# A change to a kernel

A Trainium2 kernel in raw Bass. Each change is traced through the code before it is run; then its result is given, and at the end why.

## The inputs

From the reference program:

~~~python
kernel_name = 'mk_decoder_preln_d2_seqx_r8_99a5a8'
~~~

The reference program's inputs, by name, type and shape:

~~~text
x: float32 [4, 256, 256]
ctx_2048: float32 [4, 256, 256]
itok_BxS_13_99985: int32 [4, 256]
L0_attn_Wqkv: float32 [256, 768]
L0_attn_Wo: float32 [256, 256]
L0_ffn_Wg: float32 [16, 256]
L0_ffn_W1: float32 [16, 176, 256]
L0_ffn_W3: float32 [16, 176, 256]
L0_ffn_W2: float32 [16, 256, 176]
L0_ffn_Ws1: float32 [352, 256]
L0_ffn_Ws3: float32 [352, 256]
L0_ffn_Ws2: float32 [256, 352]
L1_attn_w_qkv: float32 [768, 256]
L1_attn_w_proj: float32 [256, 256]
L1_ffn_w_gate: float32 [1024, 256]
L1_ffn_w_up: float32 [1024, 256]
L1_ffn_w_down: float32 [256, 1024]
L1_ffn_ln_weight: float32 [1024]
~~~

## The kernel

This version passes the check below. Parts that the changes do not touch are left out, as marked.

~~~python
from contextlib import ExitStack
import numpy as np
import concourse.bass as bass
from concourse import mybir
ALU = mybir.AluOpType
ACT = mybir.ActivationFunctionType
AX = mybir.AxisListType
F32 = mybir.dt.float32
F16 = mybir.dt.float16
BF16 = mybir.dt.bfloat16
I32 = mybir.dt.int32
U32 = mybir.dt.uint32
RADD = bass.bass_isa.ReduceOp.add
RMAX = bass.bass_isa.ReduceOp.max
P = 128
B, S, D = 4, 256, 256
T = B * S
KT = D // P
JT = S // P
H, HD = 16, 16
G4 = H // 4
# ... lines 22 to 30 left out
HASH_PAIRS = HASH_TILES // 2
VOCAB = 12500
INNER = 1024
LN_EPS, RMS_EPS = 1e-5, 1e-6
ROUND = 12582912.0
FP8_MAX = 448.0
# ... lines 37 to 42 stand in the diff
MIXED = {it: (MOE_PAIRS * (it - 2), MOE_PAIRS) for it in range(2, 2 + B)}
MIXED[6] = (ALL_MOE, 2 * HASH_PAIRS)
MIXED[7] = (ALL_MOE + 2 * HASH_PAIRS, HASH_PAIRS)
MIXED[8] = (ALL_MOE + 3 * HASH_PAIRS, HASH_PAIRS)
def pair_of(n):
    return ("moe", n // MOE_PAIRS, n % MOE_PAIRS) if n < ALL_MOE else \
# ... lines 49 to 61 left out
def is_limited(it):
    return 2 <= it < 7
# ... lines 64 to 95 left out
C_ID, C_QK, C_KQ, C_COS, C_SIN, C_SELH, C_PAD = 0, P, 2 * P, 3 * P, 3 * P + 32, 3 * P + 64, 3 * P + 80
C_COLS = C_PAD + 12
def constants():
# ... lines 99 to 109 left out
    for row in (0, 16, 64, 80):
        c[row:row + 16, C_SELH:C_SELH + 16] = np.eye(16)
# ... lines 112 to 122 left out
        self.sem, self.per = sem, per
    def at(self, turn, k):
        return turn * self.per + k
def decoder(nc, x, tok, w0, wg, ctxT, w1, w3, w2, tern, lnw, const, ident16, sel0, out):
    ctx = ExitStack()
    with ctx:
        cursor = [-(-nc.sbuf_base // 32) * 32]
        def sb(name, shape, dt, at=None):
            size = int(np.prod(shape[1:])) * {F32: 4, F16: 2, BF16: 2, I32: 4}[dt]
            if at is None:
                at = cursor[0]
                cursor[0] += -(-size // 32) * 32
            t = nc.alloc_sbuf_tensor_at(name, shape, dt, offset=at)
            assert at + size <= nc.sbuf_usable_end, (name, at + size)
            return t
        def sig(name, per=1):
            return Signal(ctx.enter_context(nc.semaphore(name)), per)
        xs = sb("xs", [P, 2 * B, D], F32)
        cst = sb("cst", [P, C_COLS], F32)
        id16 = sb("id16", [P, P], F16)
        idb = sb("idb", [P, P], BF16)
        mask_qk = sb("mask_qk", [P, 4, P], BF16)
        mask_kq = sb("mask_kq", [P, 4, P], BF16)
        selh = sb("selh", [P, H, P], BF16)
        half = sb("half", [P, 11], F32)
        wt_at = cursor[0]
        w0h = sb("w0h", [P, 2080], F16)
        w0l = sb("w0l", [P, 2080], F16)
        c8 = sb("c8", [P, B, KT, D], F16)
        wt = sb("wt", [P, 3, TERN], F16, at=wt_at)
        assert cursor[0] >= wt_at + 3 * TERN * 2
        wt0 = sb("wt0", [P, TERN], F16)
        csw = sb("csw", [P, B, KT, 2], F32)
        ch = sb("ch", [P, B, KT, D], F16)
        cl = sb("cl", [P, B, KT, D], F16)
        wh = [sb(f"w{n}h", [P, W_COLS], F16) for n in (1, 3)]
        wl = [sb(f"w{n}l", [P, W_COLS], F16) for n in (1, 3)]
        w2h = sb("w2h", [P, W_COLS], F16)
        w2l = sb("w2l", [P, W_COLS], F16)
# ... lines 162 to 165 left out
        hh = sb("hh", [P, 2, 512], F16, at=stage_at + 6144)
        hl = sb("hl", [P, 2, 512], F16)
        tstage = sb("tstage", [P, TERN], F32, at=stage_at + 8192)
        absj = sb("absj", [P, 1024], BF16, at=stage_at + 16384)
        sels = sb("sels", [P, MOE_PAD], F16)
        yah = sb("yah", [P, 3, KT, S], F16)
        yal = sb("yal", [P, 3, KT, S], F16)
        qTs, kTs = zip(*[(sb(f"qT{n}", [P, H // 2, S], F16), sb(f"kT{n}", [P, H // 2, S], F16)) for n in range(2)])
        pk0 = sb("pk0", [P, 2, 2, 512], F32)
        pk1e = sb("pk1e", [P, 2, 512], F32)
        qst = sb("qst", [P, JT, H, 64], F16)
        kst = sb("kst", [P, JT, H, 64], F16)
        vts = [sb(f"vt{n}", [P, JT, H, 32], F32) for n in range(2)]
# ... lines 179 to 186 left out
        yTh = sb("yTh", [P, KT, S], F16)
        yTl = sb("yTl", [P, KT, S], F16)
        ra_at = cursor[0]
        rA = sb("rA", [P, 512], F32)
        rB = sb("rB", [P, 512], F32)
        rr_at = cursor[0]
# ... lines 193 to 201 stand in the diff
        am = sb("am", [P, 8], F32)
        sf = sb("sf", [P, 8], F32)
        ri = sb("ri", [P, 8], F32)
        sc = sb("sc", [P, 8], F32)
        sd = sb("sd", [P, 8], F32)
        cmb = sb("cmb", [P, JT, KT, 2], F32)
        qf = sb("qf", [P, JT, D], F32, at=ra_at)
        cf = sb("cf", [P, JT, D], F32, at=rr_at)
        qh = sb("qh", [P, JT, D], F16)
        qq = sb("qq", [P, JT, D], F16)
# ... lines 212 to 226 left out
        ctk = sb("ctk", [P, JT, P], F16)
        cT = sb("cT", [P, T], F16)
# ... lines 229 to 251 left out
        fqT = sb("fqT", [P, 2, 8, P], F16, at=w_at + 32768)
# ... lines 253 to 263 left out
        fyT = sb("fyT", [P, 2, KT, S], F16, at=w_at + 45376)
        cd = sb("cd", [P, E1, KT, D], F32, at=w_at + 55616)
        ps = ctx.enter_context(nc.psum_tensor("ps", [P, 8, 512], F32))
        def bank16(n, dt=F16):
            return ps[:, n, :].bitcast(dt)
        ident = cst[:, C_ID:C_ID + P]
        def slice_of(q):
            n, part = (2, q - 2) if 2 <= q < 2 + B else (q % 2, q // 2 if q < 2 else q // 2 - B // 2)
            cols = slice(part * W_SLICE, (part + 1) * W_SLICE)
# ... lines 273 to 312 left out
        qk_hi = sig("qk_hi", 2)
        v_ok = sig("v_ok", 2)
        qk_st = sig("qk_st", 2)
        st_T = sig("st_T", 4)
        st_a = sig("st_a", 2)
# ... lines 318 to 324 stand in the diff
        s_exp = sig("s_exp", 6)
        p_ok = sig("p_ok", 12)
        pm_ok = sig("pm_ok", 12)
        av_ok = sig("av_ok", 4)
        oT_ok = sig("oT_ok", 2)
# ... lines 330 to 382 left out
        for it in range(ITS):
# ... lines 384 to 393 left out
        for it in range(ITS):
# ... lines 395 to 398 left out
        for it in range(ITS):
# ... lines 400 to 402 left out
        for it in range(ITS - 1):
# ... lines 404 to 407 left out
        def _(sp):
            sp.dma_start(xb[:, 0:1], x_v[:, 0:1]).then_inc(d_x.sem, 16)
            sp.dma_start(cst[:, :], const).then_inc(d_c.sem, 16)
            sp.dma_start(w0s[:, 0:KT * QKV], w0[:, 0:KT * QKV]).then_inc(d_wqkv.sem, 16)
            sp.dma_start(id16[:, :], ident16).then_inc(d_id.sem, 16)
            sp.dma_start(xb[:, 1:B], x_v[:, 1:B]).then_inc(d_rest.sem, 16)
            sp.dma_start(w0s[:, KT * QKV:2048], w0[:, KT * QKV:2048]).then_inc(d_w0.sem, 16)
            sp.dma_start(w0s[:, 2048:2080], wg).then_inc(d_w0.sem, 16)
# ... lines 416 to 434 stand in the diff
            sp.wait_ge(d_out.sem, 16 * B)
        @block.gpsimd
        def _(g):
            def rsqrt_ln(kind, b):
                ln = ln_turn[kind, b]
                g.wait_ge(moments.sem, ln + 1)
                g.tensor_tensor(ve[:, ln % 2, :], mv[:, ln % 2, :, 1], half[:, 8:10], ALU.add).then_inc(veps.sem, 1)
# ... lines 442 to 445 left out
                if by_scalar(kind, b):
                    g.tensor_tensor(nsh[:, ln % 2, :], mv[:, ln % 2, :, 0], half[:, 2:4], ALU.mult)
                g.tensor_tensor(rstd[:, ln % 2, :], ve[:, ln % 2, :], half[:, 0:2], ALU.pow).then_inc(rstd_ok.sem, 1)
                if by_scalar(kind, b):
                    g.wait_ge(rstd_ok.sem, ln + 1)
                    g.tensor_tensor(nmr[:, ln % 2, :], nsh[:, ln % 2, :], rstd[:, ln % 2, :], ALU.mult).then_inc(shift_ok.sem, 1)
            def split_lo(q):
                if q == 6:
                    g.wait_ge(m_ok.sem, 2)
                g.wait_ge(wst_hi.sem, q + 1)
                _, high, low = slice_of(q)
                for a in range(0, W_SLICE, LOW_PIECE):
                    cols = slice(a, a + LOW_PIECE)
                    last = g.tensor_tensor(low[:, cols], stage[:, q % STAGES, cols], high[:, cols], ALU.subtract)
                last.then_inc(wst_lo.sem, 1)
            def limited(it, n):
                for par in range(2):
                    g.wait_ge(p_ok.sem, p_ok.at(it, 2 * n + par + 1))
                    part = pk1[n // 3][:, par, :].rearrange("p (h q) -> p h q", q=P) if n % 3 == 0 else \
                        pk0[:, n % 3 - 1, par, :].rearrange("p (h q) -> p h q", q=S)[:, :, 0:P]
                    g.affine_select(part, part, [[0, 4 if n % 3 == 0 else 2], [1, P]], ALU.is_ge, 0.0, base=0,
# ... lines 467 to 472 left out
            def ternary(n):
# ... lines 474 to 476 left out
                if n == 0:
                    g.tensor_scalar(wms[:, 0:1], wsc[:, 0:1], 1.0 / (QKV * D), 1e-5, ALU.mult, ALU.max)
                    stepped(g.tensor_scalar(wms[:, 1:2], aall[:, 2:3], 1.0 / (D * D), 1e-5, ALU.mult, ALU.max))
                else:
                    stepped(g.tensor_scalar(wms[:, n + 1:n + 2], wsc[:, 0:1], 1.0 / (INNER * D), 1e-5, ALU.mult, ALU.max))
                ks = slice(0, 2) if n == 0 else slice(n + 1, n + 2)
                g.tensor_tensor(winv[:, ks], wms[:, ks], half[:, 2:2 + ks.stop - ks.start], ALU.pow).then_inc(t_scale.sem, 1)
# ... lines 484 to 486 left out
                for a, z, k in parts:
                    last = g.tensor_scalar(w[:, a:z], w[:, a:z], winv[:, k:k + 1], ROUND, ALU.mult, ALU.add)
# ... lines 489 to 493 left out
                g.tensor_scalar(wt0[:, :] if n == 0 else wt[:, n - 1, :], w, -ROUND, 1.0, ALU.add, ALU.mult).then_inc(tern_q.sem, 1)
            def products(t, c):
# ... lines 496 to 501 left out
                g.tensor_tensor(fw[:, j, c * 512:(c + 1) * 512], fh[:, j, c * 512:(c + 1) * 512],
                                lnwb[:, c * 512:(c + 1) * 512], ALU.mult).then_inc(f_w.sem, 1)
            def inverse_root(t):
                j = t % 2
                g.wait_ge(f_sq.sem, t + 1)
                stepped(g.tensor_tensor(sse[:, j:j + 1], ssq[:, j:j + 1], half[:, 10:11], ALU.add))
                g.tensor_tensor(rms[:, j:j + 1], sse[:, j:j + 1], half[:, 0:1], ALU.pow).then_inc(f_p.sem, 1)
# ... lines 509 to 512 left out
            def low_parts(it, j):
                g.wait_ge(qk_hi.sem, qk_hi.at(it, j + 1))
                q = rr[:, j, 0:D].rearrange("p (h c) -> p h c", h=H)
                k = rr[:, j, D:2 * D].rearrange("p (h c) -> p h c", h=H)
                g.tensor_tensor(qst[:, j, :, 2 * HD:3 * HD], q, qst[:, j, :, 0:HD], ALU.subtract)
                g.tensor_tensor(kst[:, j, :, HD:2 * HD], k, kst[:, j, :, 0:HD], ALU.subtract).then_inc(qk_st.sem, 1)
            def cleared():
                g.memset(half[:, 0:2], -0.5)
                g.memset(half[:, 2:8], -1.0)
                g.memset(half[:, 8:10], LN_EPS)
                g.memset(half[:, 10:11], RMS_EPS)
# ... lines 524 to 532 stand in the diff
                    g.memset(vt[:, :, :, HD:HD + 1], 1.0).then_inc(k_pool.sem, 1)
            def context_maximum():
                g.wait_ge(c_amax.sem, 1)
                g.partition_all_reduce(cam2[:, :], cam[:, :], P, RMAX).then_inc(c_all.sem, 1)
            def context_split():
                g.wait_ge(c_hi.sem, 1)
                for b in range(B):
                    last = g.tensor_tensor(cl[:, b, :, :], cs[:, b, :, :], ch[:, b, :, :], ALU.subtract)
# ... lines 541 to 644 left out
        def _(pe):
            def turn32(src, ready, value, bank=7):
                pe.wait_ge(ready, value)
                for kt in range(KT):
                    for j in range(JT):
                        mm = pe.transpose(ps[:, bank, kt * S + j * P:kt * S + (j + 1) * P],
                                          src[:, j, kt * P:(kt + 1) * P], ident)
                mm.then_inc(fT.sem, 1)
            def awake(bank, count):
                for _ in range(count):
                    pe.matmul(ps[:, bank, :], idb[:, :], selh[:, 0:4, :], start=True, stop=True, skip_group_check=True)
            def awake_first(bank, count):
                pe.wait_ge(k_pool.sem, 1)
                for _ in range(count):
                    pe.matmul(ps[:, bank, 0:2 * P], ctk[:, 0, :], ctk[:, :, :], start=True, stop=True, skip_group_check=True)
            def turn16(src, ready, value, bank=7):
                pe.wait_ge(ready.sem, value)
                for kt in range(KT):
                    for j in range(JT):
                        mm = pe.transpose(bank16(bank)[:, kt * S + j * P:kt * S + (j + 1) * P],
# ... lines 665 to 672 left out
            def unit(n):
                first = 8 * (n // 3)
                return ([first + 2 * i for i in range(4)], P) if n % 3 == 0 else \
                       ([first + 4 * (n % 3 - 1) + 2 * i for i in range(2)], S)
            def stack(it, u):
# ... lines 678 to 686 left out
                src = (qst, kst)[u % 2]
                for pair in range(4):
                    for j in range(JT):
                        h = 8 * (u // 2) + 2 * pair
                        mm = pe.transpose(bank16(6 + u % 2)[:, pair * S + j * P:pair * S + (j + 1) * P],
                                          src[:, j, h:h + 2, :].rearrange("p h c -> p (h c)"), id16[:, :])
                mm.then_inc(st_T.sem, 1)
            def scores_max(it, n):
                if it == ITS:
                    return
                qT, kT = qTs[it % 2], kTs[it % 2]
# ... lines 698 to 703 left out
                if is_mixed(it - 1):
                    if n == 0:
                        pe.wait_ge(p_ok.sem, p_ok.at(it - 1, 12))
                    else:
                        pe.wait_ge(mx_ok.sem, mx_ok.at(it, 2 * n))
                elif n >= 3:
                    pe.wait_ge(mx_ok.sem, mx_ok.at(it, 2 * (n - 3) + 2))
# ... lines 711 to 714 left out
                tiles, width = unit(n)
                qt = 0 if n % 3 == 0 else 1
                first = max_bank(it, n)
                for par in range(2):
                    bank = ps[:, first + par, :].rearrange("p (h k) -> p h k", k=width)
                    pe.matmul(bank[:, :, width - P:width], idb[:, :], mask_qk[:, 0:len(tiles), :],
                              start=True, stop=False, skip_group_check=True)
                for i, h in enumerate(tiles):
                    for par in range(2):
                        r = 64 * par
                        mm = pe.matmul(ps[:, first + par, i * width:(i + 1) * width],
                                       qT[r:r + 48, h // 2, qt * P:(qt + 1) * P], kT[r:r + 48, h // 2, 0:width],
                                       start=False, stop=True, skip_group_check=True)
                mm.then_inc(s_max.sem, 1)
            def awake_for_output(it):
                pe.wait_ge(o_ok.sem, o_ok.at(it, 1))
                awake(1, 7)
            def awake_for_maxima(it, count):
# ... lines 733 to 750 stand in the diff
                    pe.wait_ge(f_lo.sem, f_turn["tail", B - 2] + 1)
                tiles, width = unit(n)
                kt, q0 = (1, P) if n % 3 == 0 else (0, 0)
                first = exp_bank(it, n)
                for par in range(2):
                    if is_limited(it):
                        break
                    bank = ps[:, first + par, :].rearrange("p (h q) -> p h q", q=width)
# ... lines 759 to 774 stand in the diff
                at = (grp % 2) * S
                ready = 6 * (grp // 2) + 4 + 2 * (grp % 2)
                if is_limited(it):
                    pe.wait_ge(pm_ok.sem, pm_ok.at(it - 2, ready))
                else:
# ... lines 780 to 786 left out
                for c in range(4):
                    pe.matmul(ps[32 * c:32 * c + 32, 0, at:at + S], vt[:, 0, 4 * grp + c, :],
                              pk0[:, grp % 2, c % 2, (c // 2) * S:(c // 2 + 1) * S],
                              start=True, stop=False, tile_position=(0, 32 * c), skip_group_check=True)
                for c in range(4):
                    i = 2 * (grp % 2) + c // 2
                    mm = pe.matmul(ps[32 * c:32 * c + 32, 0, at + P:at + S], vt[:, 1, 4 * grp + c, :],
                                   pk1[grp // 2][:, c % 2, i * P:(i + 1) * P],
                                   start=False, stop=True, tile_position=(0, 32 * c), skip_group_check=True)
                mm.then_inc(av_ok.sem, 1)
            def back(it, h):
# ... lines 798 to 802 left out
                for grp in range(2):
                    for j in range(JT):
                        mm = pe.transpose(ps[:, back_bank(it), grp * S + j * P:grp * S + (j + 1) * P],
                                          oTs[:, grp, j * P:(j + 1) * P], ident)
# ... lines 807 to 844 left out
            def router_turned(it):
                pe.wait_ge(ctk_ok.sem, it)
                if not is_mixed(it):
                    pe.wait_ge(mx_ok.sem, mx_ok.at(it + 1, 12))
                for j in range(JT):
                    mm = pe.transpose(bank16(0)[:, j * P:(j + 1) * P], ctk[:, j, :], id16[:, :])
# ... lines 851 to 888 left out
            def first_product(n, which, bank, ready):
                kind, b, p = pair_of(n)
                s = slot_of(kind, b)
                for par in range(tiles_of(n)):
                    for m, (a, c) in enumerate(((0, 0), (0, 1), (1, 0))):
                        for kt in range(KT):
                            w = (wh, wl)[a][which][:, kt * MOE_PAD + (2 * p + par) * P:kt * MOE_PAD + (2 * p + par + 1) * P] \
                                if kind == "moe" else (ch, cl)[a][:, p, kt, par * P:(par + 1) * P]
                            mm = pe.matmul(ps[:, bank, par * S:(par + 1) * S], w, (yah, yal)[c][:, s, kt, :],
                                           start=(m == 0 and kt == 0), stop=(m == 2 and kt == KT - 1))
                mm.then_inc(ready.sem, 1)
            def spread(n):
# ... lines 901 to 904 left out
                for par in range(tiles_of(n)):
                    mm = pe.matmul(ps[:, gate_bank(n), par * S:(par + 1) * S],
                                   sels[:, (2 * p + par) * P:(2 * p + par + 1) * P],
                                   cT[:, b * S:(b + 1) * S], start=True, stop=True)
                mm.then_inc(e_c.sem, 1)
            def down(n):
                kind, b, p = pair_of(n)
                last = tiles_of(n) - 1
                if kind == "moe":
# ... lines 914 to 916 left out
                    bank, first, final = 1, p == 0, n + 1 == pairs_upto(kind, b)
                    terms = [(hh[:, n % 2], w2h), (hh[:, n % 2], w2l), (hl[:, n % 2], w2h)]
                else:
# ... lines 920 to 922 left out
                    bank, first, final = gate_bank(n), True, True
                    terms = [(hs[:, n % 3], None)]
                for par in range(last + 1):
                    for j in range(JT):
                        for m, (inner, w) in enumerate(terms):
                            w = cd[:, p, par, :] if w is None else w[:, (2 * p + par) * D:(2 * p + par + 1) * D]
                            mm = pe.matmul(ps[:, bank, j * D:(j + 1) * D],
                                           inner[:, par * S + j * P:par * S + (j + 1) * P], w,
                                           start=(first and par == 0 and j == 0 and m == 0),
                                           stop=(final and par == last and m + 1 == len(terms)),
                                           skip_group_check=True)
# ... lines 934 to 940 left out
            def outs(it, k):
                first, count = MIXED.get(it, (0, 0))
                if k < count:
                    spread(first + k)
                if 0 < k <= count and (k < MOE_PAIRS or not is_mixture(it)):
                    down(first + k - 1)
# ... lines 947 to 970 left out
            def rounded_turned(b):
# ... lines 972 to 976 left out
                for kt in range(KT):
                    for j in range(JT):
                        mm = pe.transpose(bank16(bank)[:, kt * S + j * P:kt * S + (j + 1) * P],
                                          qh[:, j, kt * P:(kt + 1) * P], id16[:, :])
                mm.then_inc(fr_T.sem, 1)
            def inner_turned(t):
# ... lines 983 to 986 left out
                for c in range(8):
                    if c % 4 == 0:
                        pe.wait_ge(f_q.sem, f_q.at(t, c // 4 + 1))
                    mm = pe.transpose(ps[:, FFN_TURN + c // 4, (c % 4) * P:(c % 4 + 1) * P],
                                      ff[:, t % 2, c * P:(c + 1) * P], ident)
# ... lines 992 to 1265 left out
        def _(act):
            first_cols = KT * QKV
            def first_weights_high(part):
                cols = (slice(0, first_cols), slice(first_cols, 2080))[part]
                act.wait_ge((d_wqkv, d_w0)[part].sem, (16, 32)[part])
                act.activation(w0h[:, cols], w0s[:, cols], ACT.Copy).then_inc(w0_hi.sem, 1)
            def masks_made():
                act.wait_ge(d_c.sem, 16)
                act.activation(idb[:, :], ident, ACT.Copy)
                act.activation(mask_qk[:, :, :], cst[:, None, C_QK:C_QK + P].to_broadcast([P, 4, P]), ACT.Copy)
                act.activation(mask_kq[:, :, :], cst[:, None, C_KQ:C_KQ + P].to_broadcast([P, 4, P]), ACT.Copy)
                act.activation(selh[:, :, :], cst[:, C_SELH:C_SELH + H, None].to_broadcast([P, H, P]),
                               ACT.Copy).then_inc(k_const.sem, 1)
            def context_high():
                act.wait_ge(d_ctx.sem, 16)
                act.activation(ch[:, :, :, :], cs[:, :, :, :], ACT.Copy).then_inc(c_hi.sem, 1)
            def normed(kind, b):
                ln = ln_turn[kind, b]
                dst = y if kind == "head" else yr
# ... lines 1285 to 1291 left out
                for j in range(JT):
                    last = act.activation(dst[:, j, :], xs[:, 2 * (b % B) + j, :], ACT.Identity,
                                          scale=rstd[:, ln % 2, j:j + 1], bias=nmr[:, ln % 2, j:j + 1])
                last.then_inc(ya_ok.sem, 1)
            def split_hi(kind, b, dst, bank=7):
                act.wait_ge(fT.sem, f_turn[kind, b] + 1)
                act.activation(dst, ps[:, bank, :].rearrange("p (k t) -> p k t", k=KT), ACT.Copy).then_inc(f_hi.sem, 1)
            def output_high(it):
                split_hi("output", it, yTh[:, :, :])
            def rounded_rows(kind, b):
                src, dst, ready = {"head": (y, qh, hq_ok), "output": (o, qq, q_ok), "ffn": (y, qh, fr_ok)}[kind]
# ... lines 1303 to 1307 left out
                for j in range(JT):
                    last = act.activation(qf[:, j, :], src[:, j, :], ACT.Copy, scale=sc[:, j:j + 1], bias=ROUND)
                last.then_inc(r_q.sem, 1)
                act.wait_ge(r_q.sem, r_turn[kind, b] + 1)
                act.activation(dst[:, :, :], qf[:, :, :], ACT.Copy, bias=-ROUND).then_inc(ready.sem, 1)
            def quantised(kind, b, bank=7):
                act.wait_ge(q_T.sem, q_turn[kind, b] + 1)
                act.activation(yTh[:, :, :], bank16(bank)[:, 0:KT * S].rearrange("p (k t) -> p k t", k=KT),
                               ACT.Copy).then_inc(q_ev.sem, 1)
# ... lines 1317 to 1323 left out
            def stacks(it, j):
# ... lines 1325 to 1329 left out
                q = rr[:, j, 0:D].rearrange("p (h c) -> p h c", h=H)
                k = rr[:, j, D:2 * D].rearrange("p (h c) -> p h c", h=H)
                act.activation(vts[it % 2][:, j, :, 0:HD], ps[:, 7, 0:D].rearrange("p (h c) -> p h c", h=H), ACT.Copy,
                               scale=1.0 if it < B else scalh[:, it % 2, j:j + 1]).then_inc(v_ok.sem, 1)
                for slot in range(2):
                    act.activation(qst[:, j, :, slot * HD:(slot + 1) * HD], q, ACT.Copy)
                    last = act.activation(kst[:, j, :, 2 * slot * HD:(2 * slot + 1) * HD], k, ACT.Copy)
                last.then_inc(qk_hi.sem, 1)
            def turned_queries(it, u):
# ... lines 1339 to 1341 left out
                act.activation(qTs[it % 2][:, 4 * u:4 * u + 4, :], bank16(6)[:, :].rearrange("p (a t) -> p a t", a=4),
                               ACT.Copy).then_inc(st_a.sem, 1)
            def turned_keys(it, u):
                if it == ITS:
                    return
                act.wait_ge(st_T.sem, st_T.at(it, 2 * u + 2))
                act.activation(kTs[it % 2][:, 4 * u:4 * u + 4, :], bank16(7)[:, :].rearrange("p (a t) -> p a t", a=4),
                               ACT.Copy).then_inc(st_d.sem, 1)
# ... lines 1350 to 1363 stand in the diff
                    act.wait_ge(av_ok.sem, av_ok.at(it, n - 3))
                for par in range(2):
                    dst = pk1[n // 3][:, par, :] if n % 3 == 0 else pk0[:, n % 3 - 1, par, :]
                    act.activation(dst, ps[:, exp_bank(it, n) + par, :], ACT.Exp,
                                   scale=float(HD) ** -0.5).then_inc(p_ok.sem, 1)
# ... lines 1369 to 1376 left out
            def router_turned(b):
                act.wait_ge(cw_T.sem, b + 1)
                act.activation(cT[:, b * S:(b + 1) * S], bank16(0)[:, 0:S], ACT.Copy).then_inc(cw_ok.sem, 1)
            def slices(q):
# ... lines 1381 to 1384 left out
                act.activation(slice_of(q)[1], stage[:, q % STAGES, :], ACT.Copy).then_inc(wst_hi.sem, 1)
# ... lines 1386 to 1399 left out
            def inner_high(n):
# ... lines 1401 to 1404 left out
                act.activation(hh[:, n % 2, 0:w], hs[:, n % 3, 0:w], ACT.Copy).then_inc(e_hi.sem, 1)
            def sil(it, k):
                first, count = MIXED.get(it, (0, 0))
                if k and is_mixture(it):
                    inner_high(first + k - 1)
                if k < count:
                    silu_of(first + k)
# ... lines 1412 to 1414 left out
            def rounded_turned(b):
                act.wait_ge(fr_T.sem, b + 1)
                act.activation(fyT[:, b % 2, :, :], bank16(rounded_bank(b))[:, 0:KT * S].rearrange("p (k t) -> p k t", k=KT),
                               ACT.Copy).then_inc(fr_ev.sem, 1)
            def silu(t, c):
# ... lines 1420 to 1422 left out
                act.activation(fs[:, j, c * 512:(c + 1) * 512], ps[:, ffn_banks(t, c)[0], :], ACT.Silu,
                               scale=gg[:, b % 2, 0, j:j + 1]).then_inc(f_sil.sem, 1)
            def squares(t):
                j = t % 2
                act.wait_ge(f_h.sem, f_h.at(t, 2))
                act.activation(fsq[:, j, :], fh[:, j, :], ACT.Square, scale=float(INNER) ** -0.5,
                               accum_out=ssq[:, j:j + 1]).then_inc(f_sq.sem, 1)
            def rounded(t):
# ... lines 1431 to 1434 left out
                for c in range(2):
                    act.activation(ff[:, j, c * 512:(c + 1) * 512], fw[:, j, c * 512:(c + 1) * 512], ACT.Copy,
                                   scale=gd[:, j:j + 1], bias=ROUND).then_inc(f_q.sem, 1)
            def down(t):
                for c in range(2):
                    act.wait_ge(f_qT.sem, f_qT.at(t, c + 1))
                    act.activation(fqT[:, t % 2, 4 * c:4 * c + 4, :],
                                   ps[:, FFN_TURN + c, :].rearrange("p (c t) -> p c t", c=4),
                                   ACT.Copy, bias=-ROUND).then_inc(f_ev.sem, 1)
# ... lines 1444 to 1494 left out
            def phase_b0(it):
# ... lines 1496 to 1499 left out
                sil(it, 8)
                quantised("context", it)
                if it == 0:
                    slices(7)
                    slices(8)
# ... lines 1505 to 1511 stand in the diff
                    normed("head", it + 2)
                if it == 3:
                    magnitudes(1)
                sil(it, 11)
                sil(it, 12)
            def phase_b1(it):
                b = it - B
                sil(it, 7)
                rounded_rows("output", b)
                quantised("output", b, turn_bank(it))
                sil(it, 8)
                sil(it, 9)
# ... lines 1524 to 1530 stand in the diff
                experts_hi("hash", b, turn_bank(it))
                if b < 2:
                    magnitudes(b + 2)
                sil(it, 11)
                sil(it, 12)
            first_weights_high(0)
            normed("head", 0)
            first_turn(0)
            masks_made()
            first_weights_high(1)
            context_high()
            stacks(0, 0)
            stacks(0, 1)
# ... lines 1544 to 1550 stand in the diff
                phase_a(it)
                phase_b0(it)
            for it in range(B, ITS - 1):
                phase_a(it)
                phase_b1(it)
            last = ITS - 1
# ... lines 1557 to 1625 left out
        def _(dve):
# ... lines 1627 to 1631 left out
            TT, TS = dve.tensor_tensor, dve.tensor_scalar
            def to_e4m3(out16, src, e, m):
                for part in range(3):
                    link(to_e4m3_part(out16, src, e, m, part))
                return to_e4m3_part(out16, src, e, m, 3)
            def to_e4m3_part(out16, src, e, m, part):
                if part == 0:
                    return TS(e.bitcast(U32), src.bitcast(U32), 0x7F800000, None, ALU.bitwise_and)
                if part == 1:
                    return TS(m, e, FP8_LEAST, FP8_ROUND, ALU.max, ALU.mult)
                if part == 2:
                    return TT(e, src, m, ALU.add)
                return TT(out16, e, m, ALU.subtract)
# ... lines 1645 to 1655 left out
            def normalised(kind, b, dst=y, own=True):
                ln = ln_turn[kind, b]
                dve.wait_ge(rstd_ok.sem, ln + 1)
                if dst is y:
# ... lines 1660 to 1664 left out
                for j in range(JT):
                    last = TS(dst[:, j, :], tile_of(b % B, j), mv[:, ln % 2, j, 0:1], rstd[:, ln % 2, j:j + 1],
                              ALU.subtract, ALU.mult)
# ... lines 1668 to 1672 left out
            def constants_made():
                dve.wait_ge(d_c.sem, 16)
                dve.tensor_copy(gm[:, :, 4:12], cst[:, None, C_PAD:C_PAD + 8].to_broadcast([P, JT, 8]))
                dve.tensor_copy(mk[:, :, 16:20], cst[:, None, C_PAD:C_PAD + 4].to_broadcast([P, JT, 4]))
            def token_experts():
# ... lines 1678 to 1684 left out
                TT(toh[:, :, :], tge[:, :, 0:E1], tge[:, :, 1:E1 + 1], ALU.subtract).then_inc(t_ok.sem, 1)
            def first_weights_low(part):
                a, z = ((0, KT * QKV), (KT * QKV, 2080))[part]
                dve.wait_ge(w0_hi.sem, part + 1)
                TT(w0l[:, a:z], w0s[:, a:z], w0h[:, a:z], ALU.subtract).then_inc(w0_lo.sem, 1)
# ... lines 1690 to 1696 left out
            def context_scaled():
                dve.wait_ge(c_all.sem, 1)
                link(TS(cam[:, :], cam2[:, :], 1e-6, None, ALU.max))
                TS(csw[:, :, :, :].rearrange("p e k n -> p (e k n)"), cam[:, :], 1.0 / FP8_MAX, None, ALU.mult)
                link(dve.reciprocal(cri[:, :], cam[:, :]))
                link(TS(cam2[:, :], cri[:, :], FP8_MAX, None, ALU.mult))
                link(TT(blocks(cq), blocks(cs), cam2[:, :, None].to_broadcast([P, 16, P]), ALU.mult))
            def context_rounded(part):
                last = to_e4m3_part(flat(c8), flat(cq), flat(ce), flat(cm), part)
                if part < 3:
# ... lines 1707 to 1709 left out
            def split_lo(kind, b, dst, high, bank=7):
                dve.wait_ge(f_hi.sem, f_turn[kind, b] + 1)
                TT(dst, ps[:, bank, :].rearrange("p (k t) -> p k t", k=KT), high, ALU.subtract).then_inc(f_lo.sem, 1)
# ... lines 1713 to 1715 left out
            def int8(kind, b, src, scales):
# ... lines 1717 to 1721 left out
                TS(sd[:, 0:2], sf[:, 0:2], 1.0 / 127.0, None, ALU.mult)
                link(dve.reciprocal(ri[:, 0:2], sf[:, 0:2]))
                for worth, w in scales:
                    TS(worth, sd[:, 0:2], wms[:, w:w + 1], None, ALU.mult)
                TS(sc[:, 0:2], ri[:, 0:2], 127.0, None, ALU.mult).then_inc(r_sc.sem, 1)
            def low_parts(it, j):
# ... lines 1728 to 1730 left out
                q = rr[:, j, 0:D].rearrange("p (h c) -> p h c", h=H)
                k = rr[:, j, D:2 * D].rearrange("p (h c) -> p h c", h=H)
                TT(qst[:, j, :, 2 * HD:3 * HD], q, qst[:, j, :, 0:HD], ALU.subtract)
                TT(kst[:, j, :, HD:2 * HD], k, kst[:, j, :, 0:HD], ALU.subtract).then_inc(qk_st.sem, 1)
            def maximum(it, n):
                if it == ITS:
                    return
                dve.wait_ge(s_max.sem, s_max.at(it, n + 1))
# ... lines 1739 to 1754 stand in the diff
                dve.wait_ge(oo_ps.sem, oo_ps.at(it, h + 1))
                heads = ps[:, back_bank(it), :].rearrange("p (g j h c) -> p g j h c", g=2, j=JT, h=4)
                for j in range(JT):
                    last = dve.reciprocal(rc[:, j, :, :], heads[:, :, j, :, HD])
                link(last)
                for j in range(JT):
                    last = TT(o[:, j, P * h:P * h + P].rearrange("p (g h c) -> p g h c", g=2, h=4), heads[:, :, j, :, 0:HD],
                              rc[:, j, :, :, None].to_broadcast([P, 2, 4, HD]), ALU.mult)
# ... lines 1763 to 1774 left out
            def queries_keys(it, j):
# ... lines 1776 to 1778 left out
                if it < B:
                    qk = ps[:, 6, :].rearrange("p (h c) -> p h c", c=HD)
                    cosb = cst[:, None, C_COS + HD * j:C_COS + HD * (j + 1)].to_broadcast([P, 2 * H, HD])
                    TT(rA[:, :].rearrange("p (h c) -> p h c", c=HD), qk, cosb, ALU.mult)
                    pairs = lambda t: t.rearrange("p (h c two) -> p h c two", c=HD // 2, two=2)
                    for s_ in range(2):
                        sinb = cst[:, C_SIN + HD * j:C_SIN + HD * (j + 1)].rearrange("p (c two) -> p c two", two=2)[:, None, :, s_]
                        last = TT(pairs(rB[:, :])[:, :, :, s_], pairs(ps[:, 6, :])[:, :, :, 1 - s_],
                                  sinb.to_broadcast([P, 2 * H, HD // 2]), ALU.mult)
                    link(last)
                    TT(rr[:, j, :], rA[:, :], rB[:, :], ALU.add).then_inc(rope_ok.sem, 1)
                else:
                    TS(rr[:, j, :], ps[:, 6, :], scalh[:, it % 2, j:j + 1], None, ALU.mult).then_inc(rope_ok.sem, 1)
                dve.wait_ge(rope_ok.sem, rope_ok.at(it, j + 1))
            def router_scores(b):
# ... lines 1794 to 1796 left out
                TT(lgt[:, :, :], lg, lnm[:, :, None].to_broadcast([P, JT, E0]), ALU.add).then_inc(lg_d.sem, 1)
            def router_groups(b):
# ... lines 1799 to 1801 left out
                link(TT(prob[:, :, :], lex[:, :, :], lrc[:, :, None].to_broadcast([P, JT, E0]), ALU.mult))
# ... lines 1803 to 1810 left out
                link(TT(gs[:, :, :], gm[:, :, 0:4], gr[:, :, 0:4], ALU.is_gt))
                link(TS(gs1[:, :, :], gs[:, :, :], -1.0, None, ALU.add))
            def router_experts(b):
                for j in range(JT):
                    last = TT(cw[:, j, :].rearrange("p (g e) -> p g e", g=4), prob[:, j, :].rearrange("p (g e) -> p g e", g=4),
                              gs[:, j, :, None].to_broadcast([P, 4, 4]), ALU.mult)
                link(last)
                for j in range(JT):
                    last = TT(mk[:, j, 0:E0].rearrange("p (g e) -> p g e", g=4), cw[:, j, :].rearrange("p (g e) -> p g e", g=4),
                              gs1[:, j, :, None].to_broadcast([P, 4, 4]), ALU.add)
# ... lines 1821 to 1828 left out
                link(TT(cw[:, :, :], mk[:, :, 0:E0], mr[:, :, 0:E0], ALU.subtract))
                link(dve.tensor_copy(ctk[:, :, 0:E0], cw[:, :, :]))
                TT(ctk[:, :, E0:2 * E0], cw[:, :, :], ctk[:, :, 0:E0], ALU.subtract).then_inc(ctk_ok.sem, 1)
            def times_up(n):
# ... lines 1833 to 1836 left out
                TT(hs[:, n % 3, 0:w], hs[:, n % 3, 0:w], ps[:, up_bank(n), 0:w], ALU.mult).then_inc(e_hb.sem, 1)
            def times_share(n):
# ... lines 1839 to 1841 left out
                TT(hs[:, n % 3, 0:w], hs[:, n % 3, 0:w], ps[:, gate_bank(n), 0:w], ALU.mult).then_inc(e_hc.sem, 1)
            def inner_low(n):
                dve.wait_ge(e_hi.sem, n + 1)
                w = tiles_of(n) * S
                TT(hl[:, n % 2, 0:w], hs[:, n % 3, 0:w], hh[:, n % 2, 0:w], ALU.subtract).then_inc(e_lo.sem, 1)
            def own_added(n):
# ... lines 1848 to 1854 left out
                for j in range(JT):
                    last = dve.scalar_tensor_tensor(tile_of(b, j), ps[:, gate_bank(n), j * D:(j + 1) * D],
                                                    toh[:, 2 * b + j, p:p + 1], tile_of(b, j), ALU.mult, ALU.add)
                last.then_inc(e_add.sem, 1)
                dve.wait_ge(e_add.sem, turn + 1)
            def hb(it, k):
                first, count = MIXED.get(it, (0, 0))
                if k and is_mixture(it) and not (k == 8 and it < B):
                    inner_low(first + k - 1)
                if k < count:
                    times_up(first + k)
# ... lines 1866 to 1868 left out
            def own(it, k):
                first, count = MIXED.get(it, (0, 0))
                if first >= ALL_MOE and 0 < k <= count:
                    own_added(first + k - 1)
            def experts_added(b):
                dve.wait_ge(e_dn.sem, pairs_upto("moe", b))
                TT(xj(b), xj(b), ps[:, 1, :].rearrange("p (j d) -> p j d", j=JT), ALU.add).then_inc(xm_ok.sem, 1)
# ... lines 1876 to 1889 left out
            def inner(t, c):
# ... lines 1891 to 1895 left out
                dve.scalar_tensor_tensor(fh[:, j, cols], ps[:, ffn_banks(t, c)[1], :], gg[:, b % 2, 1, j:j + 1],
                                         fs[:, j, cols], ALU.mult, ALU.mult).then_inc(f_h.sem, 1)
# ... lines 1898 to 1901 left out
            def rounded(t):
# ... lines 1903 to 1905 left out
                link(TS(gb[:, one], ga[:, one], rms[:, one], 1e-5, ALU.mult, ALU.max))
                TS(gf[:, one], gb[:, one], wms[:, 4:5], 1.0 / 127.0, ALU.mult, ALU.mult)
# ... lines 1908 to 1910 left out
                TS(gd[:, one], gc[:, one], 127.0, rms[:, one], ALU.mult, ALU.mult).then_inc(f_g.sem, 1)
            def added(t):
                b, j = divmod(t, 2)
                dve.wait_ge(f_dn.sem, t + 1)
                dve.scalar_tensor_tensor(tile_of(b, j), ps[:, ffn_out_bank(t), 0:D], gf[:, j:j + 1], tile_of(b, j),
                                         ALU.mult, ALU.add).then_inc(f_add.sem, 1)
# ... lines 1917 to 1986 left out
            def phase_b0(it):
# ... lines 1988 to 2005 left out
                maximum(it + 1, 4)
                context_factors(it)
                if b:
                    router_experts(b - 1)
                hb(it, 9)
# ... lines 2011 to 2017 stand in the diff
                context_added(it)
# ... lines 2019 to 2024 stand in the diff
                hb(it, 7)
                maximum(it + 1, 2)
                hc(it, 7)
                own(it, 7)
                maximum(it + 1, 3)
# ... lines 2030 to 2033 left out
                hc(it, 8)
                own(it, 8)
                if b == 0:
                    router_experts(it - 1)
                hb(it, 9)
# ... lines 2039 to 2050 stand in the diff
                dve.wait_ge(att_ok.sem, b + 1)
                TT(xj(b), xj(b), ps[:, 6, :].rearrange("p (j d) -> p j d", j=JT), ALU.add).then_inc(x_ok.sem, 1)
                dve.wait_ge(x_ok.sem, 2 * b + 1)
            def context_quantised(b):
                dve.wait_ge(y_ok.sem, y_turn["context", b] + 1)
                if b == B - 1:
# ... lines 2057 to 2059 left out
                TS(sd[:, 0:4], sf[:, 0:4], 1.0 / FP8_MAX, None, ALU.mult)
                link(dve.reciprocal(ri[:, 0:4], sf[:, 0:4]))
                link(TS(sc[:, 0:4], ri[:, 0:4], FP8_MAX, None, ALU.mult))
                link(TT(four(cf), four(y), sc[:, 0:4, None].to_broadcast([P, 4, P]), ALU.mult))
                to_e4m3(qq[:, :, :].rearrange("p j d -> p (j d)"), cf[:, :, :].rearrange("p j d -> p (j d)"),
                        rA[:, :], rB[:, :]).then_inc(q_ok.sem, 1)
            def context_factors(b):
                for j in range(JT):
                    last = TT(cmb[:, j, :, :], sd[:, 2 * j:2 * j + 2, None].to_broadcast([P, KT, 2]), csw[:, b, :, :], ALU.mult)
                link(last)
            def context_added(b):
                dve.wait_ge(xa_ok.sem, b + 1)
                scaled = rr[:, :, :].rearrange("p j (k n c) -> p (j k n) c", k=KT, n=2)
                link(TT(scaled, ps[:, 6:8, :].rearrange("p j (k n c) -> p (j k n) c", k=KT, n=2),
                        cmb[:, :, :, :].rearrange("p j k n -> p (j k n)")[:, :, None].to_broadcast([P, 8, P]), ALU.mult))
                link(TT(xj(b), xj(b), rr[:, :, 0:D], ALU.add))
                TT(xj(b), xj(b), rr[:, :, D:2 * D], ALU.add).then_inc(x_ok.sem, 1)
# ... lines 2077 to 2080 left out
            def ternary_added(it):
                b = it - B
                dve.wait_ge(att_ok.sem, it + 1)
                for j in range(JT):
                    last = dve.scalar_tensor_tensor(tile_of(b, j), ps[:, out_bank(it), j * D:(j + 1) * D], scal[:, j:j + 1],
                                                    tile_of(b, j), ALU.mult, ALU.add)
# ... lines 2087 to 2102 left out
            maxima_low(0)
# ... lines 2104 to 2214 left out
~~~

## The check

Each version is built for the chip and then run in the instruction-level simulator with its race detector on. The run must end, and the outputs must be finite and agree with the reference within bounds. A version can fail by a data race, a semaphore race, a deadlock, NaN or inf, wrong values, a read of memory that it has not written, or a refusal by the build. The simulator fills memory that was never written with NaN and refuses most reads of bytes that still belong to an earlier tile. The race detector takes semaphore waits and drains, with what follows from them, as order. Queue order serves between TensorE's matmuls and transposes, except in the row-tile case below; on another engine it does not order a compute instruction's write after an earlier compute instruction's read, whatever the distance. It also counts as data races, when nothing orders them, two engines on one PSUM bank and 32-partition quadrant, reads included; two matmuls from different row tiles of one tiling mode into one bank and quadrant; and two Pool instructions in which different Q7 cores both read or both write the same 16 partitions, the cores being counted from each operand's start partition. A wait on an engine's compute instruction covers its earlier compute instructions. Most reads of SBUF or PSUM bytes last written under another tensor's name are refused, padding included.

## Change 1, to the kernel above

~~~diff
--- before.py
+++ after.py
@@ -37,6 +37,7 @@
 FP8_LEAST = 2.0 ** -6
 FP8_ROUND = 1.5 * 2.0 ** 20
 MASKED = -1e30
+M_UNIT = 64.0
 MAX_BANKS = (2, 4, 0)
 ITS = 2 * B
 ALL_MOE = B * MOE_PAIRS
@@ -193,9 +194,9 @@
         rr = sb("rr", [P, JT, 512], F32)
         pk1o = sb("pk1o", [P, 2, 512], F32)
         pk1 = (pk1e, pk1o)
-        nmx = sb("nmx", [P, JT, H], F32)
-        mtok = sb("mtok", [P, JT, 2, 64], BF16)
-        mT = sb("mT", [P, S], BF16)
+        nmx = sb("nmx", [P, JT, 2, H // 2], F32)
+        mh = sb("mh", [P, S], F16)
+        ml = sb("ml", [P, S], F16)
         oTs = sb("oTs", [P, 2, S], F32)
         rc = sb("rc", [P, 2, JT, 4], F32)
         o = sb("o", [P, JT, D], F32)
@@ -318,7 +319,7 @@
         st_d = sig("st_d", 2)
         s_max = sig("s_max", 6)
         mx_ok = sig("mx_ok", 12)
-        m_hi = sig("m_hi")
+        d_m = sig("d_m", 64)
         m_lo = sig("m_lo")
         m_T = sig("m_T")
         m_ok = sig("m_ok")
@@ -416,19 +417,32 @@
             sp.dma_start(cs[:, :, :, :], ctxT).then_inc(d_ctx.sem, 16)
             sp.dma_start(tki[:, :], tok).then_inc(d_sel.sem, 16)
             sp.dma_start(sels[:, :], sel0).then_inc(d_sel.sem, 16)
+            def maxima_rows(it):
+                for half, row in ((mh, 48), (ml, 49)):
+                    sp.wait_ge(*((m_ok.sem, m_ok.at(it, 1)) if row == 48 else (m_lo.sem, m_lo.at(it, 1))))
+                    for par in range(2):
+                        r = 64 * par + row
+                        sp.dma_start(qTs[it % 2][r:r + 1, :, :],
+                                     half[8 * par:8 * par + 8, :]).then_inc(d_m.sem, 16)
             sp.wait_ge(w0_lo.sem, 2)
             for q in range(W_SLICES):
+                if q in (3, 9):
+                    maxima_rows(q // 9)
                 if q >= STAGES:
                     sp.wait_ge(wst_lo.sem, q - STAGES + 1)
                 sp.dma_start(stage[:, q % STAGES, :], slice_of(q)[0]).then_inc(d_wst[q % STAGES].sem, 16)
+            maxima_rows(2)
             sp.wait_ge(wst_lo.sem, W_SLICES)
             for n in range(4):
                 if n:
+                    maxima_rows(n + 2)
                     sp.wait_ge(tern_q.sem, n)
                 sp.dma_start(tstage[:, :], tern[:, n * TERN:(n + 1) * TERN]).then_inc(d_ts.sem, 16)
+            maxima_rows(6)
             sp.wait_ge(xm_ok.sem, B)
             sp.dma_start(cd[:, :, :, :], ctxT).then_inc(d_cd.sem, 16)
             sp.dma_start(lnwb[:, :], lnw[None, :].to_broadcast([P, INNER])).then_inc(d_lnw.sem, 16)
+            maxima_rows(7)
             with sp.Fori(0, B) as b:
                 sp.wait_ge(f_add.sem, 2 * b + 2)
                 sp.dma_start(out_v[:, bass.ds(b, 1)], xb[:, bass.ds(b, 1)]).then_inc(d_out.sem, 16)
@@ -524,9 +538,9 @@
                 for vt in vts:
                     g.memset(vt[:, :, :, :], 0.0)
                 g.memset(qst[:, :, :, 48:64], 0.0)
-                g.memset(kst[:, :, :, 48:64], 0.0)
+                g.memset(kst[:, :, :, 48:50], M_UNIT)
+                g.memset(kst[:, :, :, 50:64], 0.0)
                 g.memset(asum[:, :], 0.0)
-                g.memset(mtok[:, :, :, :], 0.0)
                 g.memset(ctk[:, :, :], 1.0).then_inc(k_pool.sem, 1)
                 g.wait_ge(k_pool.sem, 1)
                 for vt in vts:
@@ -733,18 +747,17 @@
                 pe.wait_ge(mx_ok.sem, mx_ok.at(it, 8))
                 awake(2, count)
             def maxima_turned(it):
-                pe.wait_ge(m_lo.sem, m_lo.at(it, 1))
+                pe.wait_ge(mx_ok.sem, mx_ok.at(it, 12))
                 if 2 <= it <= B + 1:
                     pe.wait_ge(cw_ok.sem, it - 1)
                 for j in range(JT):
-                    mm = pe.transpose(bank16(0, BF16)[:, j * P:(j + 1) * P],
-                                      mtok[:, j, :, :].rearrange("p a c -> p (a c)"), idb[:, :])
+                    mm = pe.transpose(ps[0:H, 0, j * P:(j + 1) * P], nmx[:, j, :, :].rearrange("p r a -> p (r a)"), ident)
                 mm.then_inc(m_T.sem, 1)
             def scores_exp(it, n):
                 qT, kT = qTs[it % 2], kTs[it % 2]
                 back_by = 1 if is_mixed(it) and it < ITS - 1 else 2
                 if n == 0:
-                    pe.wait_ge(m_ok.sem, m_ok.at(it, 1))
+                    pe.wait_ge(d_m.sem, d_m.at(it, 64))
                 if n >= back_by:
                     pe.wait_ge(p_ok.sem, p_ok.at(it, 2 * (n - back_by) + 2))
                 elif it == ITS - 1 and n == 1:
@@ -759,16 +772,11 @@
                     pe.matmul(bank[:, :, 0:P], idb[:, :], mask_kq[:, 0:len(tiles), :],
                               start=True, stop=False, skip_group_check=True)
                 for i, h in enumerate(tiles):
-                    for part in range(2):
-                        for par in range(2):
-                            r = 64 * par
-                            dst = ps[:, first + par, i * width:(i + 1) * width]
-                            if part == 0:
-                                pe.matmul(dst, selh[r:r + 48, h + par, :], mT[r:r + 48, q0:S],
-                                          start=(is_limited(it) and i == 0), stop=False, skip_group_check=True)
-                            else:
-                                mm = pe.matmul(dst, kT[r:r + 48, h // 2, kt * P:(kt + 1) * P],
-                                               qT[r:r + 48, h // 2, q0:S], start=False, stop=True, skip_group_check=True)
+                    for par in range(2):
+                        r = 64 * par
+                        mm = pe.matmul(ps[:, first + par, i * width:(i + 1) * width],
+                                       kT[r:r + 50, h // 2, kt * P:(kt + 1) * P], qT[r:r + 50, h // 2, q0:S],
+                                       start=(is_limited(it) and i == 0), stop=True, skip_group_check=True)
                 mm.then_inc(s_exp.sem, 1)
             def values(it, grp):
                 vt = vts[it % 2]
@@ -1350,14 +1358,11 @@
             def turned(it, h):
                 act.wait_ge(av_ok.sem, av_ok.at(it, 2 * h + 2))
                 act.activation(oTs[:, :, :], ps[:, 0, :].rearrange("p (g t) -> p g t", g=2), ACT.Copy).then_inc(oT_ok.sem, 1)
-            def maxima_high(it):
-                act.wait_ge(mx_ok.sem, mx_ok.at(it, 12))
-                for j in range(JT):
-                    last = act.activation(mtok[:, j, :, 0:H], nmx[:, j, None, :].to_broadcast([P, 2, H]), ACT.Copy)
-                last.then_inc(m_hi.sem, 1)
             def maxima_turned(it):
                 act.wait_ge(m_T.sem, m_T.at(it, 1))
-                act.activation(mT[:, :], bank16(0, BF16)[:, 0:S], ACT.Copy).then_inc(m_ok.sem, 1)
+                if it:
+                    act.wait_ge(d_m.sem, d_m.at(it - 1, 64))
+                act.activation(mh[0:H, :], ps[0:H, 0, 0:S], ACT.Copy, scale=1.0 / M_UNIT).then_inc(m_ok.sem, 1)
             def exponentials(it, n):
                 act.wait_ge(s_exp.sem, s_exp.at(it, n + 1))
                 if n > 3:
@@ -1505,7 +1510,6 @@
                 sil(it, 9)
                 if it:
                     router_turned(it - 1)
-                maxima_high(it + 1)
                 sil(it, 10)
                 maxima_turned(it + 1)
                 if it < 2:
@@ -1524,7 +1528,6 @@
                 if b == 0:
                     router_turned(it - 1)
                 if it + 1 < ITS:
-                    maxima_high(it + 1)
                     maxima_turned(it + 1)
                 sil(it, 10)
                 normed("tail", b)
@@ -1544,7 +1547,6 @@
             for u in range(2):
                 turned_queries(0, u)
                 turned_keys(0, u)
-            maxima_high(0)
             maxima_turned(0)
             normed("head", 1)
             for it in range(B):
@@ -1739,16 +1741,17 @@
                 first = 8 * (n // 3) + (4 * (n % 3 - 1) if n % 3 else 0)
                 heads, width = (4, P) if n % 3 == 0 else (2, S)
                 for par in range(2):
-                    dve.tensor_reduce(nmx[:, int(n % 3 > 0), first + par:first + 2 * heads:2],
+                    dve.tensor_reduce(nmx[:, int(n % 3 > 0), par, first // 2:first // 2 + heads],
                                       ps[:, max_bank(it, n) + par, :].rearrange("p (h k) -> p h k", k=width),
                                       AX.X, ALU.max, negate=True).then_inc(mx_ok.sem, 1)
             def maxima_low(it):
                 if it == ITS:
                     return
-                dve.wait_ge(m_hi.sem, m_hi.at(it, 1))
-                for j in range(JT):
-                    last = TT(mtok[:, j, :, H:2 * H], nmx[:, j, None, :].to_broadcast([P, 2, H]), mtok[:, j, :, 0:H], ALU.subtract)
-                last.then_inc(m_lo.sem, 1)
+                dve.wait_ge(m_ok.sem, m_ok.at(it, 1))
+                if it:
+                    dve.wait_ge(d_m.sem, d_m.at(it - 1, 64))
+                dve.scalar_tensor_tensor(ml[0:H, :], ps[0:H, 0, 0:S], 1.0 / M_UNIT, mh[0:H, :],
+                                         ALU.mult, ALU.subtract).then_inc(m_lo.sem, 1)
             def normal(it, h):
                 if it > B:
                     dve.wait_ge(r_q.sem, r_turn["output", it - 1 - B] + 1)
@@ -2011,7 +2014,6 @@
                 hc(it, 9)
                 maximum(it + 1, 5)
                 own(it, 9)
-                maxima_low(it + 1)
                 if b < B - 2:
                     first_norm(b + 2)
                 hb(it, 10)
@@ -2019,6 +2021,7 @@
                 hc(it, 10)
                 own(it, 10)
                 ending(it)
+                maxima_low(it + 1)
             def phase_b1(it):
                 b = it - B
                 output_rounded(it)
@@ -2039,12 +2042,12 @@
                 maximum(it + 1, 5)
                 hc(it, 9)
                 own(it, 9)
-                maxima_low(it + 1)
                 hb(it, 10)
                 hc(it, 10)
                 experts_lo("hash", b, turn_bank(it))
                 own(it, 10)
                 ending(it)
+                maxima_low(it + 1)
             def output_low(it):
                 split_lo("output", it, yTl[:, :, :], yTh[:, :, :])
             def output_added(b):
~~~

### Trace

**Step 1. Hunks in order.**
- `M_UNIT = 64.0` is added.
- `nmx` becomes `[P, JT, 2, 8]` F32. `mtok` and `mT` give way to `mh` and `ml`, both `[P, 256]` F16.
- Semaphore `m_hi` becomes `d_m`, with 64 per turn.
- SP gains `maxima_rows(it)` for it = 0..7: four DMAs each into rows 48, 49, 112 and 113 of `qTs[it % 2]`.
- Pool sets `kst` columns 48:50 to 64 and drops the `mtok` memset.
- PE `maxima_turned` waits `mx_ok` and transposes fp32 `nmx` into 16 partitions of bank 0.
- `scores_exp` waits `d_m` and uses K = 50 without the `selh` matmul.
- ACT loses `maxima_high`, and its `maxima_turned` writes `mh`.
- DVE `maximum` stores by parity. `maxima_low` reads PSUM, writes `ml`, and moves behind `ending(it)`.

**Step 2. Space.** Old: `mtok` 2·2·64·2 = 512 bytes, `mT` 512. New: `mh` 512, `ml` 512. `nmx` stays at 128. No later address moves.

**Step 3. Head mapping.** `maximum` n=0 has first 0 and 4 heads: parity par goes to slots 0..3, heads par, par+2, par+4, par+6. n=1 has first 4, since 4*(1-1)=0 plus 8*0 gives 0; corrected: first is 0 in query tile 1, slots 0..1. n=2 has first 4, slots 2..3. n=3 has first 8, slots 4..7. n=5 has first 12, slots 6..7. Slot is therefore h//2. Every slot of both tiles is written: tile 0 by n = 0, 3, tile 1 by n = 1, 2, 4, 5. The rearrangement `p r a -> p (r a)` puts head h at row 8*par + h//2. The DMA sends `half[8 * par:8 * par + 8, :]` to `[r, 0..7, :]`, and the matmul reads `qT[r:r + 50, h // 2, ...]` at r = 64*par. These agree.

**Step 4. Value.** `qst` columns 48:64 are zero and `kst` 48:50 are 64, so `kTs` rows 48 and 49 are 64 after `turned_keys`, which copies all 128 partitions. ACT writes `kst` slots 0 and 2 (columns 0..15, 32..47), and the low parts write 16..31, so the constants survive. The product adds 64·(mh+ml), about -max. `ml` may be an fp16 subnormal, with a step near 2^-24; times 64 that is about 4e-6. The same shift applies to all keys of one query, so it cancels in the softmax. The causal diagonal is unmasked, so no maximum is -1e30.

**Step 5. PSUM flags.** In limited turns the i=0 matmul has start=True and clears the bank's bits. i=1.. are start=False on clear columns, so they overwrite, as the Trainium skill's PSUM page states. In other turns the mask matmul starts the group, and columns outside the mask have clear bits. Parity 0 and 1 use different banks, so the row tiles at 0 and 64 do not meet.

**Step 6. Operands.** The fp32 transpose takes `[128, 16]` with `ident` to `ps[0:16, 0, 128 cols]`, which is legal. `scalar_tensor_tensor` has one PSUM input and one SBUF input, both at partition 0. The output is fp16 in SBUF. The DMA goes SBUF to SBUF with 8 × 256 elements into one row. Dim 0 carries the partition on both sides and later dims stay inside the row. The destination is `[1, 8, 256]` against source `[8, 256]`: would the builder refuse unequal ranks? The counts are 2048 each; no printed line decides it. It stays as a risk.

**Step 7. Counts.** `d_m.at(it, 64)` is 64 at turn 0, 256 at turn 3, 512 at turn 7. Each turn has 2·2 DMAs of 16 = 64. Could turn it+1's increments fill turn it's wait? `maxima_rows(it+1)` waits `m_ok` for it+1, and ACT made that after `act.wait_ge(d_m.sem, d_m.at(it - 1, 64))`, read with its own turn. No mixing.

**Step 8. Reuse of mh and ml.** ACT overwrites `mh` only after the earlier turn's 64, which includes the DMAs of `ml`, themselves behind `m_lo`. So DVE's read of `mh` is over too. DVE has the same wait before writing `ml`. Rows 0:16 alone are read, and all are written.

**Step 9. nmx.** PE reads it after `mx_ok.at(it, 12)`, covering the earlier reductions. The next turn's `maximum` follows `maxima_low(it)`, which waits `m_ok` ← `m_T` ← the transposes. Moving the call behind `ending(it)` still leaves it before the next phase. Ordered.

**Step 10. qTs.** The row DMA waits `m_ok(it)`, which covers ACT's earlier `turned_queries(it)`; `scores_max` reads only r:r+48. `turned_queries(it+2)` overwrites the rows: ACT has by then waited `d_m(it)` in `maxima_turned(it+1)` and each `s_exp(it)`. PE reads rows 48, 49 only after `d_m`.

**Step 11. Bank 0.** After `m_ok` DVE now also reads it, late, behind `ending`. PE work after `scores_exp(it, 0)` is ordered by `d_m` ← `m_lo`. Does any expert or output product write bank 0 between `maxima_turned` and `scores_exp`? Printed banks are 1 for MoE sums and 6 and 7 for what `output_added` and `context_added` read. `gate_bank`, `up_bank` and `out_bank` are left out. Not decided here.

**Step 12. SP order.** Slice 3 waits for `m_ok(0)`; ACT's printed prologue has no `slices` before `maxima_turned(0)`. Before slice 9, turn 1 is needed: ACT does `slices(7)`, `slices(8)`, then `maxima_turned(1)`, and no later slice lies between. Pool's `m_ok >= 2` at q == 6 needs `d_m` 64, already issued. The base reached `m_ok` 2 through `m_lo(1)`; now it goes through `mx_ok.at(1, 12)`, and only `own(0, 9)`, empty, lay between, so coverage is kept. Ternary n=1 follows rows 3 (made in phase 2), while `magnitudes(1)` is in phase 3. n=2 and n=3 follow rows 4 and 5, made in phases 3 and 4, for magnitudes in phases 4 and 5. `cd` follows rows 6, made in phase 5, before the hash pairs of phase 6; rows 7 come after it. No cycle is seen. If PE issued `scores_exp(it+1, 0)` ahead of products that `ending(it)` needs, there would be one; those lines are left out.

**Step 13. Removed waits.** ACT loses its direct `mx_ok` wait but gets it through `m_T`. PE's lost `m_lo` wait covered `hc(it, 9)` and `own(it, 9)` in late phases; the share and add steps carry `e_hc` and `e_add`.

**Step 14. Weighing.** No printed line shows a fault. The riskiest new access is the DMA into rows 48/49 of `qTs`, closed by `sp.wait_ge` on `m_ok`/`m_lo` and PE's wait on `d_m.at(it, 64)`. The remaining risks are DVE's late read of bank 0, PE's order against `ending`, and the DMA shapes. A pass is expected.

Verdict before the run: it passes the check (chance of passing: 74 in 100).

### Result

The version passed the check.

## Why change 1 passed

A near version deadlocked:

~~~text
DeadlockException: Deadlock detected!
simulate(): machine quiescent with 53 timeline(s) still parked — deadlock:
  core 0 I-260: parked on SemWait { wait: SyncWait { sync_type: semaphore, id: 151, ant_name: Some("m_ok"), wait_mode: sem_ge_imm, wait_value: Some(8), wait_reg: None }, receive_overhead_ns: 0 }
  core 0 I-4800: parked on SemWait { wait: SyncWait { sync_type: semaphore, id: 113, ant_name: Some("d_cd"), wait_mode: sem_ge_imm, wait_value: Some(16), wait_reg: None }, receive_overhead_ns: 29 }
  core 0 I-6504: parked on SemWait { wait: SyncWait { sync_type: semaphore, id: 180, ant_name: Some("e_a"), wait_mode: sem_ge_imm, wait_value: Some(55), 
~~~

From that version to this one:

~~~diff
--- before.py
+++ after.py
@@ -440,8 +440,8 @@
                 sp.dma_start(tstage[:, :], tern[:, n * TERN:(n + 1) * TERN]).then_inc(d_ts.sem, 16)
             maxima_rows(6)
-            maxima_rows(7)
             sp.wait_ge(xm_ok.sem, B)
             sp.dma_start(cd[:, :, :, :], ctxT).then_inc(d_cd.sem, 16)
             sp.dma_start(lnwb[:, :], lnw[None, :].to_broadcast([P, INNER])).then_inc(d_lnw.sem, 16)
+            maxima_rows(7)
             with sp.Fori(0, B) as b:
                 sp.wait_ge(f_add.sem, 2 * b + 2)
~~~

The easiest place to break was SP's single queue, where each `maxima_rows` wait holds back every load behind it. Turn 7's rows wait for `m_ok.at(7, 1)`, which is 8. ACT makes that increment in `phase_b1(6)`, in `maxima_turned(it + 1)`, after `sil(it, 8)` for turn 6.

`MIXED[6]` starts at `ALL_MOE`, so turn 6 already works on hash pairs, and their `down` takes its weights from `cd`. In the near version `maxima_rows(7)` stood before `sp.dma_start(cd[:, :, :, :], ctxT)`. The message shows both ends of the cycle: I-260 waits for `m_ok` 8 and I-4800 for `d_cd` 16. I-6504 waits for `e_a` 55. Likely I-4800 is PE's hash `down`, whose waits are left out, and I-6504 is on ACT ahead of the eighth `m_ok`.

Here `maxima_rows(7)` follows the `cd` and `lnwb` loads, and `maxima_rows(6)` is the last row call ahead of them. Its rows are made in phase 5, before any hash pair. The rule comes from the code and the message: a parked queue issues nothing behind its wait, so no load that the awaited increment depends on may stand there. The output DMAs after `maxima_rows(7)` wait for `f_add`.

The trace in hindsight. Step 12 decided it: it placed rows 6 in phase 5, the `cd` load before the hash pairs of phase 6, and rows 7 after that load. It did not spell out the cycle that the other order makes, and step 14 named the `qTs` row DMA as the riskiest access instead. 

The result settles for the checker what steps 6, 11 and 12 left open: the build accepts the `[1, 8, 256]` against `[8, 256]` DMA, DVE's late read of bank 0 draws no report, and PE's order against `ending` closes no cycle. Steps 11 and 12 rested on left-out bank functions and PE phase lines. The slice part of step 12 also depends on `STAGES`, which is not printed. No run shows the chip.

To carry over. When waits on compute results are added to a queue that also issues loads, check for each wait which later loads on that queue the awaited increment itself depends on, in the last turns as well as the first.
